# A change to a kernel

A Trainium2 kernel in raw Bass. Each change is traced through the code before it is run; then its result is given, and at the end why.

## The inputs

From the reference program:

~~~python
kernel_name = 'mk_sandwich_d1_jaxref_r8_333c8b'
~~~

The reference program's inputs, by name, type and shape:

~~~text
L0_attn_hidden_states: float32 [2, 1024, 512]
L0_attn_Wq: float32 [512, 4096]
L0_attn_Wk: float32 [512, 1024]
L0_attn_Wv: float32 [512, 1024]
L0_attn_Wo: float32 [4096, 512]
L0_ffn_w1: float32 [1376, 512]
L0_ffn_w2: float32 [1376, 512]
L0_ffn_w3: float32 [512, 1376]
~~~

## The kernel

This version passes the check below. Parts that the changes do not touch are left out, as marked.

~~~python
from contextlib import ExitStack
import numpy as np
import concourse.bass as bass
from concourse import mybir
F32 = mybir.dt.float32
F16 = mybir.dt.float16
BF16 = mybir.dt.bfloat16
ALU = mybir.AluOpType
ACT = mybir.ActivationFunctionType
AX = mybir.AxisListType
P = 128
HID = 512
NC = HID // P
HEADS, KVH = 32, 8
GRP = HEADS // KVH
BATCH, SEQ, WIN = 2, 1024, 64
# ... lines 17 to 24 left out
QW = GRP * P
KVW = 2 * P
WW = QW + KVW + HID
WSCALE = 256.0
# ... lines 29 to 43 left out
class Tile:
    def __init__(self, i, p):
        self.i, self.p = i, p
    def real(self):
        return not isinstance(self.i, int) or 0 <= STEP * self.i + self.p < TURNS
    def back(self, lag):
        q = self.p - lag
        return Tile(self.i + q // STEP, q % STEP) if q // STEP else Tile(self.i, q)
    def count(self):
        return self.i * STEP + (self.p + 1)
def wait_tile(eng, sem, t, back=0):
    v = t.count() - back
    if isinstance(v, int) and v <= 0:
        return
    eng.wait_ge(sem, v)
def turns(eng, last_lag, turn):
    for p in range(STEP):
        turn(Tile(0, p))
    with eng.Fori(1, STEPS) as i:
        for p in range(STEP):
            turn(Tile(i, p))
    for p in range(last_lag):
        turn(Tile(STEPS, p))
def layer(nc, x, wq, wk, wv, wo, wf, cosc, sinc, winmask, causal, cumsum, identc, keepc, dq, out):
# ... lines 68 to 72 left out
    wo_v = wo.rearrange("(k c p) n -> c k p n", p=P, c=GRP)
# ... lines 74 to 77 left out
    with ExitStack() as whole:
# ... lines 79 to 82 left out
        xh = sbw("xh", [P, NC, TILES, P], F16)
        xl = sbw("xl", [P, NC, TILES, P], F16)
        rows = sbw("rows", [P, TILES, HID], F32)
        ident = sbw("ident", [P, P], F32)
        bank = [whole.enter_context(nc.psum_tensor(f"bank{j}", [P, 512], F32)) for j in range(8)]
# ... lines 88 to 94 left out
def attention(nc, sem, bank, rows, xh, xl, ident, stats, x_rows, wq_v, wk_v, wv_v, wo_v, wf_v, wf_p, dq_v, dq_p,
              cosc, sinc, winmask, causal, cumsum, identc, keepc):
    with ExitStack() as ctx:
        def sb(name, shape, dt=F32):
            return ctx.enter_context(nc.sbuf_tensor(name, shape, dt))
        xn = sb("xn", [P, STEP, HID])
        xshift = sb("xshift", [P, TILES])
        cos = sb("cos", [P, 2, STEP, P // 2])
        sin = sb("sin", [P, 2, STEP, 2, P // 2])
        win = sb("win", [P, 2, 512], BF16)
        identb = sb("identb", [P, P], BF16)
        cau = sb("cau", [P, 512], BF16)
        cum = sb("cum", [P, 130])
        cumh = sb("cumh", [P, 130], F16)
        keep = sb("keep", [P, 2])
        raw_qkv = sb("raw_qkv", [P, QW + KVW])
        raw_o = sb("raw_o", [P, HID])
        wh = sb("wh", [P, 8, WW], F16)
        wl = sb("wl", [P, 8, WW], F16)
        qc = sb("qc", [P, 2, 512])
        qs = sb("qs", [P, 2, 512])
        qe = sb("qe", [P, 2, 512])
# ... lines 117 to 123 stand in the diff
        kabs = sb("kabs", [P, 2, P])
        gh = sb("gh", [P, 2, P], F16)
        gl = sb("gl", [P, 2, P], F16)
        ke = sb("ke", [P, 2, P])
        edT = sb("edT", [P, 2, 130])
        kt = sb("kt", [P, 2, P])
# ... lines 130 to 136 stand in the diff
        nkm = sb("nkm", [P, 2, 1])
        ksum = sb("ksum", [P, 2, 1])
        rks = sb("rks", [P, 2, 1])
        qmx = sb("qmx", [P, 2, GRP])
        nqm = sb("nqm", [P, 2, GRP])
        qsum = sb("qsum", [P, 2, GRP])
        rq = sb("rq", [P, 2, GRP])
        pmx = sb("pmx", [P, 2, GRP])
        psm = sb("psm", [P, 2, GRP])
        rp = sb("rp", [P, 2, GRP])
        f_raw = sb("f_raw", [P, NF4_PIECE])
        f_abs = sb("f_abs", [P, NF4_PIECE])
        f_nrm = sb("f_nrm", [P, NF4_PIECE])
        f_max = sb("f_max", [P, 2, NF4_PIECE // BLK])
        f_safe = sb("f_safe", [P, NF4_PIECE // BLK])
        f_rec = sb("f_rec", [P, NF4_PIECE // BLK])
        f_s = sb("f_s", [P, 8, NF4_PIECE])
        f_acc = sb("f_acc", [P, NF4_PIECE])
        f_dq = sb("f_dq", [P, NF4_PIECE])
        PQ, PKV, X0, X1, SC, SM, PO, PW = bank
        kneg = PKV[:, 2 * P:3 * P]
        ked = SM[:, 0:P]
        su = SM[:, 0:P]
# ... lines 160 to 166 stand in the diff
        s = {n: sem("s_" + n) for n in names}
        part_columns = ((0, 256), (256, 512), (512, 768), (QW + KVW, WW))
        def part_of(job, part):
            lo, hi = part_columns[part]
            src = raw_qkv[:, lo:hi] if part < 3 else raw_o[:]
            kind, n = ("wqk", job * 3 + (part + 1)) if part < 3 else ("wo", job + 1)
            return src, lo, hi, s[kind + "_sc"], s[kind + "_hi"], s[kind + "_lo"], n
        x_in = [sem(f"x_in{g}") for g in range(TILES // STEP)]
        x_bank = bank[0:4]
        acc = rows
        t_index = lambda t: t.i % (TILES // STEP)
        block = ctx.enter_context(nc.Block())
        @block.sync
        def _(sp):
            def load_x(g):
                ts = slice(g * STEP, (g + 1) * STEP)
                sp.dma_start(rows[:, ts, :], x_rows[:, ts, :]).then_inc(x_in[g], 16)
            def load_weights(c, k, job):
                if not (isinstance(job, int) and job == 0):
# ... lines 186 to 229 left out
        def _(pool):
            nc.gpsimd.memset(vm[:], 0.0).then_inc(s["z_id"], 1)
            def rotate_q(t):
                r = t.p % 2
                wait_tile(pool, s["qrope_d"], t)
                nc.gpsimd.tensor_tensor(qc[:, r, :], qc[:, r, :], qs[:, r, :], ALU.add).then_inc(s["qrope_p"], 1)
            def rotate_k(t):
                r = t.p % 2
                wait_tile(pool, s["krope_d"], t)
                nc.gpsimd.tensor_tensor(kc[:, r, :], kc[:, r, :], ks[:, r, :], ALU.add).then_inc(s["krope_p"], 1)
            def softmax_q(t):
                r = t.p % 2
                wait_tile(pool, s["rq_d"], t)
                v = qe[:, r, :].rearrange("p (h n) -> p h n", h=GRP)
                nc.gpsimd.tensor_tensor(v, v, rq[:, r, :].unsqueeze(2).to_broadcast([P, GRP, P]),
                                        ALU.mult).then_inc(s["qn_p"], 1)
            def softmax_p(t):
                r = t.p % 2
                wait_tile(pool, s["rp_d"], t)
# ... lines 249 to 254 stand in the diff
                nc.gpsimd.tensor_tensor(wl[:, job % 8, lo:hi], src, wh[:, job % 8, lo:hi], ALU.subtract).then_inc(low, 1)
            def nf4_add(t):
                for k in NF4_STEPS[t.p]:
                    pool.wait_ge(s["f_sd"], t.i * 15 + (k + 1))
                    if k == 1:
                        if not (isinstance(t.i, int) and t.i == 0):
                            pool.wait_ge(s["f_dqd"], t.i)
                        nc.gpsimd.tensor_tensor(f_acc[:], f_s[:, 0, :], f_s[:, 1, :], ALU.add).then_inc(s["f_ad"], 1)
                    elif k > 1:
                        pool.wait_ge(s["f_ad"], t.i * 14 + (k - 1))
                        nc.gpsimd.tensor_tensor(f_acc[:], f_acc[:], f_s[:, k % 8, :], ALU.add).then_inc(s["f_ad"], 1)
            def split_wo(job):
                src, lo, hi, scaled, high, _, n = part_of(job, 3)
                pool.wait_ge(s["raw_b"], (job + 1) * 16)
                nc.gpsimd.tensor_scalar(src, src, WSCALE, None, ALU.mult).then_inc(scaled, 1)
                pool.wait_ge(scaled, n)
                nc.gpsimd.tensor_copy(wh[:, job % 8, lo:hi], src).then_inc(high, 1)
                split_low(job, 3)
            for job in range(NC):
                for part in range(3):
                    split_low(job, part)
                split_wo(job)
# ... lines 277 to 289 stand in the diff
                    split_low(t.i + NC, t.p)
                if isinstance(t.i, int) and t.i == 0:
# ... lines 292 to 298 stand in the diff
                r = t.p % 2
                wait_tile(act, s["kv_done"], t)
# ... lines 301 to 308 stand in the diff
                wait_tile(act, s["nkm_a"], t)
                nc.scalar.activation(ke[:, r, :], PKV[:, 0:P], ACT.Exp, bias=nkm[:, r, :], scale=1.0 / WSCALE,
                                     accum_out=ksum[:, r, :]).then_inc(s["ke_ev"], 1)
                nc.scalar.activation(kabs[:, r, :], PKV[:, 0:P], ACT.Abs, scale=1.0 / WSCALE).then_inc(s["kabs_ev"], 1)
                wait_tile(act, s["kabs_ev"], t)
                nc.scalar.activation(kabs[:, r, :], kabs[:, r, :], ACT.Exp, scale=-1.0).then_inc(s["e1_ev"], 1)
                wait_tile(act, s["e1_ev"], t)
                nc.scalar.activation(kabs[:, r, :], kabs[:, r, :], ACT.Ln, bias=1.0).then_inc(s["l1_ev"], 1)
            def q_exps(t):
                r = t.p % 2
                wait_tile(act, s["qmx_d"], t)
                nc.scalar.activation(nqm[:, r, :], qmx[:, r, :], ACT.Copy, scale=1.0 / WSCALE).then_inc(s["nqm_a"], 1)
                wait_tile(act, s["nqm_a"], t)
                wait_tile(act, s["qrope_d"], t)
                wait_tile(act, s["qsT_done"], t, 2)
                for h in range(GRP):
                    last = nc.scalar.activation(qe[:, r, h * P:(h + 1) * P], PQ[:, h * P:(h + 1) * P], ACT.Exp,
                                                bias=nqm[:, r, h:h + 1], scale=1.0 / WSCALE,
                                                accum_out=qsum[:, r, h:h + 1])
                last.then_inc(s["q_exp"], 1)
            def decays(t):
                r = t.p % 2
                wait_tile(act, s["small_done"], t)
                nc.scalar.activation(krT[:, 1 - r, :], SM[:, 260:260 + WIN], ACT.Copy)
                wait_tile(act, s["sc_done"], t, 1)
                nc.scalar.activation(krT[:, 2 + r, :], SM[:, 260 + WIN:260 + P], ACT.Copy).then_inc(s["krT_ev"], 1)
                wait_tile(act, s["qt_d"], t, 2)
                wait_tile(act, s["sr_d"], t, 1)
                nc.scalar.activation(edT[:, r, :], SM[:, P:P + 130], ACT.Exp)
                nc.scalar.activation(ked, ked, ACT.Exp, scale=-1.0).then_inc(s["dec_ev"], 1)
            def copy_qrT(t):
                wait_tile(act, s["qrT_done"], t)
                wait_tile(act, s["sc_done"], t, 2)
                nc.scalar.activation(qrT[:, t.p % 2].rearrange("p b h n -> p h b n"),
                                     X0[:].rearrange("p (h b n) -> p h b n", h=GRP, b=2), ACT.Copy)\
                    .then_inc(s["qrT_ev"], 1)
            def p_exps(t):
                r = t.p % 2
                wait_tile(act, s["pmx_d"], t)
                wait_tile(act, s["pt_done"], t, 2)
                for j in range(GRP):
                    last = nc.scalar.activation(pr[:, r, j * P:(j + 1) * P], SC[:, j * P:(j + 1) * P], ACT.Exp,
                                                bias=pmx[:, r, j:j + 1],
                                                accum_out=psm[:, r, j:j + 1])
                last.then_inc(s["p_exp"], 1)
# ... lines 354 to 360 stand in the diff
            def nf4_abs(t):
                i = t.i
                if t.p == 0:
                    act.wait_ge(s["f_in"], i * 16 + 16)
                    if isinstance(i, int) and i == 0:
                        act.wait_ge(s["f_rest"], 35)
                    else:
                        act.wait_ge(s["f_maxd"], i)
                    nc.scalar.activation(f_abs[:], f_raw[:], ACT.Abs).then_inc(s["f_absd"], 1)
            def split_high(i, job, part):
                src, lo, hi, scaled, high, _, n = part_of(job, part)
                if part == 0:
                    act.wait_ge(s["raw_a"], (job + 1) * 48)
                if part == 3:
                    act.wait_ge(s["raw_b"], (job + 1) * 16)
                nc.scalar.activation(src, src, ACT.Copy, scale=WSCALE).then_inc(scaled, 1)
                if not (isinstance(i, int) and i <= 0):
                    act.wait_ge(s["q_done"] if part < 3 else s["wo_done"], i * STEP)
                act.wait_ge(scaled, n)
                nc.scalar.activation(wh[:, job % 8, lo:hi], src, ACT.Copy).then_inc(high, 1)
            def copy_o(t):
                wait_tile(act, s["o_done"], t)
                wait_tile(act, s["wo_done"], t, 2)
                nc.scalar.activation(oT[:, t.p % 2].rearrange("p h b n -> p b h n"),
                                     PO[:].rearrange("p (b h n) -> p b h n", b=2, h=GRP), ACT.Copy)\
                    .then_inc(s["oT_ev"], 1)
            def turn(t):
                l1, l2, l3 = t.back(1), t.back(2), t.back(3)
                if l3.real():
                    copy_o(l3)
                if l1.real():
                    q_exps(l1)
                    decays(l1)
                    copy_qrT(l1)
# ... lines 395 to 400 stand in the diff
                    p_exps(l1)
                if t.real():
                    split_high(t.i, t.i + NC, t.p)
                if l1.real():
                    copy_ktT(l1)
            _, _, sd, rs = stats
            def x_deviation(g):
                ts = slice(g * STEP, (g + 1) * STEP)
                act.wait_ge(s["x_var"], g + 1)
                nc.scalar.activation(sd[:, ts], sd[:, ts], ACT.Sqrt).then_inc(s["x_sd"], 1)
            x_deviation(0)
            for g in range(TILES // STEP):
                ts = range(g * STEP, (g + 1) * STEP)
                act.wait_ge(s["x_shift"], g + 1)
                for t in ts:
                    if t >= STEP:
                        act.wait_ge(s["x_turned"], t - STEP + 1)
                    nc.scalar.activation(xn[:, t % STEP, :], rows[:, t, :], ACT.Identity, scale=rs[:, t:t + 1],
                                         bias=xshift[:, t:t + 1]).then_inc(s["x_norm"], 1)
                if g + 1 < TILES // STEP:
                    x_deviation(g + 1)
                for t in ts:
                    act.wait_ge(s["x_turned"], t + 1)
                    nc.scalar.activation(xh[:, :, t, :], x_bank[t % 4][:].rearrange("p (c n) -> p c n", c=NC),
                                         ACT.Copy).then_inc(s["x_hi"], 1)
                for part in range(3):
                    split_high(-1, g, part)
            act.preload_act_table_set("natural_log_exp_and_others")
            turns(act, 3, turn)
        @block.vector
        def _(dve):
            nc.vector.memset(sr[:], 0.0).then_inc(s["sr_d"], 1)
            cos_b = lambda t, n: cos[:, t.i % 2, t.p, :].unsqueeze(1).to_broadcast([P, n, P // 2])
            sin_b = lambda t, half, n: sin[:, t.i % 2, t.p, half, :].unsqueeze(1).to_broadcast([P, n, P // 2])
            def rope(t, src, n, dc, ds, done):
                s4 = src.rearrange("p (h a n) -> p h a n", h=n, a=2)
                d4 = ds.rearrange("p (h a n) -> p h a n", h=n, a=2)
                nc.vector.tensor_tensor(dc.rearrange("p (h n) -> p h n", n=P // 2),
                                        src.rearrange("p (h n) -> p h n", n=P // 2), cos_b(t, 2 * n), ALU.mult)
                nc.vector.tensor_tensor(d4[:, :, 0, :], s4[:, :, 1, :], sin_b(t, 0, n), ALU.mult)
                nc.vector.tensor_tensor(d4[:, :, 1, :], s4[:, :, 0, :], sin_b(t, 1, n), ALU.mult).then_inc(done, 1)
            def use_k(t):
                r = t.p % 2
                wait_tile(dve, s["kv_done"], t)
                nc.vector.tensor_reduce(kmx[:, r, :], PKV[:, 0:P], AX.X, ALU.max, negate=True).then_inc(s["kmx_d"], 1)
                nc.vector.tensor_scalar(kneg, PKV[:, 0:P], 0.0, 1.0 / WSCALE, ALU.min, ALU.mult)\
# ... lines 447 to 452 stand in the diff
                wait_tile(dve, s["kneg_d"], t)
                wait_tile(dve, s["small_done"], t, 2)
                nc.vector.tensor_tensor(gh[:, r, :], kneg, kabs[:, r, :], ALU.subtract)
                nc.vector.tensor_tensor(kneg, kneg, kabs[:, r, :], ALU.subtract).then_inc(s["g_d"], 1)
            def low_decay(t):
                r = t.p % 2
                wait_tile(dve, s["g_d"], t)
                nc.vector.tensor_tensor(gl[:, r, :], kneg, gh[:, r, :], ALU.subtract).then_inc(s["gl_d"], 1)
            def use_q(t):
                r = t.p % 2
                wait_tile(dve, s["q_done"], t)
                nc.vector.tensor_reduce(qmx[:, r, :], PQ[:].rearrange("p (h n) -> p h n", h=GRP), AX.X, ALU.max,
                                        negate=True).then_inc(s["qmx_d"], 1)
                wait_tile(dve, s["qrT_done"], t, 2)
                rope(t, PQ[:], GRP, qc[:, r, :], qs[:, r, :], s["qrope_d"])
            def gla_k(t):
                r = t.p % 2
                wait_tile(dve, s["ke_ev"], t)
                nc.vector.reciprocal(rks[:, r, :], ksum[:, r, :]).then_inc(s["rks_d"], 1)
# ... lines 472 to 474 left out
                nc.vector.scalar_tensor_tensor(out=kt[:, r, :], in0=ke[:, r, :], scalar=rks[:, r, :], in1=ked,
                                               op0=ALU.mult, op1=ALU.mult).then_inc(s["kt_d"], 1)
            def gla_q(t):
# ... lines 478 to 481 left out
                nc.vector.tensor_tensor(qtT[:, r].rearrange("p b h n -> p h b n"),
                                        X0[:].rearrange("p (h b n) -> p h b n", h=GRP, b=2),
                                        edT[:, r, 0:P].rearrange("p (b n) -> p b n", b=2).unsqueeze(1)
                                        .to_broadcast([P, GRP, 2, WIN]), ALU.mult)\
                    .then_inc(s["qt_d"], 1)
            def q_sums(t):
                r = t.p % 2
                wait_tile(dve, s["q_exp"], t)
                wait_tile(dve, s["qn_p"], t, 2)
                nc.vector.reciprocal(rq[:, r, :], qsum[:, r, :]).then_inc(s["rq_d"], 1)
            def p_max(t):
                r = t.p % 2
                wait_tile(dve, s["sc_done"], t)
                nc.vector.tensor_reduce(pmx[:, r, :], SC[:].rearrange("p (h n) -> p h n", h=GRP), AX.X, ALU.max,
                                        negate=True).then_inc(s["pmx_d"], 1)
            def p_sums(t):
                r = t.p % 2
                wait_tile(dve, s["p_exp"], t)
                wait_tile(dve, s["pn_p"], t, 2)
                nc.vector.reciprocal(rp[:, r, :], psm[:, r, :]).then_inc(s["rp_d"], 1)
            def merge(t):
                wait_tile(dve, s["at_done"], t)
                wait_tile(dve, s["pn_p"], t)
                v = pr[:, t.p % 2, :]
                half = lambda a: a.rearrange("p (h n) -> p h n", h=GRP)[:, 0:2, 0:WIN]
                nc.vector.scalar_tensor_tensor(out=half(v), in0=half(X1[:]), scalar=0.0, in1=half(v),
                                               op0=ALU.max, op1=ALU.add)
                nc.vector.scalar_tensor_tensor(out=v[:, 2 * P:], in0=X1[:, 2 * P:], scalar=0.0, in1=v[:, 2 * P:],
                                               op0=ALU.max, op1=ALU.add).then_inc(s["pm_d"], 1)
            def state(t):
                r, nxt = t.p % 2, t.back(-1)
                wait_tile(dve, s["u_done"], t)
                nc.vector.tensor_tensor(su, SM[:, 0:P], sr[:, r, :], ALU.add).then_inc(s["su_d"], 1)
                if not nxt.real():
                    return
                wait_tile(dve, s["dec_ev"], nxt)
                scale = edT[:, 1 - r, P:P + 1]
                if nxt.p == 0:
                    nc.vector.tensor_tensor(em[:, 0, :], scale, keep[:, nxt.i % 2:nxt.i % 2 + 1] if isinstance(nxt.i, int)
                                            else keep[:].unsqueeze(2)[:, nxt.i % 2, :], ALU.mult).then_inc(s["em_d"], 1)
                    dve.wait_ge(s["em_d"], nxt.i)
                    scale = em[:, 0, :]
                wait_tile(dve, s["su_d"], t)
                nc.vector.tensor_scalar(sr[:, 1 - r, :], su, edT[:, r, P - 1:P], scale, ALU.mult, ALU.mult)\
                    .then_inc(s["sr_d"], 1)
            def add_out(t):
# ... lines 528 to 531 left out
                nc.vector.tensor_tensor(a, PW[:], a, ALU.add).then_inc(s["acc_d"], 1)
# ... lines 533 to 542 left out
            def nf4(t):
                i = t.i
                if t.p == 0:
# ... lines 546 to 548 left out
                    nc.vector.tensor_tensor(f_nrm[:].rearrange("p (b n) -> p b n", n=BLK), raw3,
                                            f_rec[:].unsqueeze(2).to_broadcast([P, NF4_PIECE // BLK, BLK]), ALU.mult)\
                        .then_inc(s["f_nrmd"], 1)
                    dve.wait_ge(s["f_nrmd"], i + 1)
                for k in NF4_STEPS[t.p]:
                    if k >= 8:
                        dve.wait_ge(s["f_ad"], i * 14 + max(k - 8, 1))
                    elif not (isinstance(i, int) and i == 0):
                        dve.wait_ge(s["f_ad"], i * 14 - (6 - k if k < 7 else 0))
                    nc.vector.tensor_scalar(f_s[:, k % 8, :], f_nrm[:], float(BOUND[k]), float(DELTA[k]),
                                            ALU.is_gt, ALU.mult).then_inc(s["f_sd"], 1)
            def nf4_end(i):
                dve.wait_ge(s["f_ad"], i * 14 + 14)
                if isinstance(i, int) and i == 0:
                    dve.wait_ge(s["f_rout"], 16)
                else:
                    dve.wait_ge(s["f_out"], i * 16)
                nc.vector.scalar_tensor_tensor(
                    out=f_dq[:].rearrange("p (b n) -> p b n", n=BLK), in0=f_acc[:].rearrange("p (b n) -> p b n", n=BLK),
                    scalar=float(CODE[0]), in1=f_max[:, i % 2, :].unsqueeze(2).to_broadcast([P, NF4_PIECE // BLK, BLK]),
                    op0=ALU.add, op1=ALU.mult).then_inc(s["f_dqd"], 1)
            def turn(t):
# ... lines 571 to 576 stand in the diff
                    nf4_end(t.i - 1)
                if l1.real():
                    gla_k(l1)
                if l2.real():
                    merge(l2)
                if l3.real():
                    add_out(l3)
                if l2.real():
                    state(l2)
                if l1.real():
                    p_max(l1)
                if t.real():
                    log_decay(t)
                    low_decay(t)
                if t.real() and t.p == 0:
                    nf4_blocks(t.i)
                elif t.real():
                    nf4(t)
                if l1.real():
                    p_sums(l1)
                if t.real():
                    use_q(t)
                if l1.real():
                    gla_q(l1)
                if t.real() and t.p == 0:
                    nf4(t)
            def nf4_rest():
                n = NF4_REST
                b = n // BLK
                blocks = lambda a: a[:, 0:n].rearrange("p (b n) -> p b n", n=BLK)
                spread = lambda a: a[:, 0:b].unsqueeze(2).to_broadcast([P, b, BLK])
                done = 0
                def then(ins):
                    nonlocal done
# ... lines 611 to 614 left out
                then(nc.vector.scalar_tensor_tensor(out=f_abs[:, 0:n], in0=f_dq[:, 0:n], scalar=-1.0, in1=f_dq[:, 0:n],
                                                    op0=ALU.mult, op1=ALU.max))
# ... lines 617 to 620 left out
                then(nc.vector.tensor_tensor(blocks(f_nrm), blocks(f_dq), spread(f_rec), ALU.mult))
                then(nc.vector.tensor_scalar(f_acc[:, 0:n], f_nrm[:, 0:n], float(BOUND[0]), float(DELTA[0]),
                                             ALU.is_gt, ALU.mult))
                for k in range(1, 15):
                    then(nc.vector.tensor_scalar(f_abs[:, 0:n], f_nrm[:, 0:n], float(BOUND[k]), float(DELTA[k]),
                                                 ALU.is_gt, ALU.mult))
                    then(nc.vector.tensor_tensor(f_acc[:, 0:n], f_acc[:, 0:n], f_abs[:, 0:n], ALU.add))
                then(nc.vector.scalar_tensor_tensor(out=blocks(f_dq), in0=blocks(f_acc), scalar=float(CODE[0]),
                                                    in1=spread(f_max[:, 1]), op0=ALU.add, op1=ALU.mult))
# ... lines 630 to 641 left out
            def x_scales(g):
# ... lines 643 to 647 left out
                nc.vector.scalar_tensor_tensor(out=xshift[:, ts], in0=mv[:, ts, 0], scalar=-1.0, in1=rs[:, ts],
                                               op0=ALU.mult, op1=ALU.mult).then_inc(s["x_shift"], 1)
            def x_low(g):
                for t in range(g * STEP, (g + 1) * STEP):
                    dve.wait_ge(s["x_hi"], t + 1)
                    nc.vector.tensor_tensor(xl[:, :, t, :], x_bank[t % 4][:].rearrange("p (c n) -> p c n", c=NC),
                                            xh[:, :, t, :], ALU.subtract).then_inc(s["x_lo"], 1)
# ... lines 655 to 663 left out
            nc.vector.tensor_copy(identb[:], ident[:]).then_inc(s["z_id"], 1)
            nc.vector.tensor_copy(win[:], f_s[:, 0:2, :]).then_inc(s["z_id"], 1)
            nc.vector.tensor_copy(cau[:], f_s[:, 2, :]).then_inc(s["z_id"], 1)
# ... lines 667 to 669 left out
            turns(dve, 3, turn)
        @block.tensor
        def _(pe):
            pe.wait_ge(s["id_in"], 16)
            for t in range(TILES):
# ... lines 675 to 677 left out
                for c in range(NC):
                    last = nc.tensor.transpose(x_bank[t % 4][:, c * P:(c + 1) * P], xn[:, t % STEP, c * P:(c + 1) * P],
                                               ident[:])
                last.then_inc(s["x_turned"], 1)
# ... lines 682 to 685 left out
            def decays_and_krT(t):
                r = t.p % 2
                wait_tile(pe, s["gl_d"], t)
                wait_tile(pe, s["krope_p"], t)
                wait_tile(pe, s["ktT_ev"], t, 1)
                for g, start in ((gh, True), (gl, False)):
                    nc.tensor.matmul(SM[:, 0:P], cumh[:, 0:P], g[:, r, :], start=start, stop=not start)
                for g, start in ((gh, True), (gl, False)):
                    nc.tensor.matmul(SM[:, P:P + 130], g[:, r, :], cumh[:], start=start, stop=not start)
                nc.tensor.transpose(SM[:, 260:260 + P], kc[:, r, :], ident[:]).then_inc(s["small_done"], 1)
            def turn_q(t):
                r = t.p % 2
                wait_tile(pe, s["qrope_p"], t)
                wait_tile(pe, s["qt_d"], t, 1)
                for h in range(GRP):
                    last = nc.tensor.transpose(X0[:, h * P:(h + 1) * P], qc[:, r, h * P:(h + 1) * P], ident[:])
                last.then_inc(s["qrT_done"], 1)
            def gla_scores(t):
                r = t.p % 2
                wait_tile(pe, s["qt_d"], t)
# ... lines 706 to 713 stand in the diff
                        j = 2 * b + hp
                        last = nc.tensor.matmul(X1[:, j * P:j * P + keys],
                                                qtT[:, r, b, 2 * hp:2 * hp + 2, :].rearrange("p h n -> p (h n)"),
                                                ktT[:, r, 0:keys], start=False, stop=(j == 3))
                last.then_inc(s["at_done"], 1)
            def project_out(t):
                if t.p == 0:
                    pe.wait_ge(s["wo_lo"], t.i + NC)
                wait_tile(pe, s["oT_ev"], t)
                wait_tile(pe, s["acc_d"], t, 1)
                sl = slot(t)
                for h in range(GRP):
                    for k, w in enumerate((wh, wl)):
                        last = nc.tensor.matmul(PW[:], oT[:, t.p % 2, h].rearrange("p b n -> p (b n)"),
                                                w[:, sl + h, QW + KVW:WW],
                                                start=(h == 0 and k == 0), stop=(h == GRP - 1 and k == 1))
                last.then_inc(s["wo_done"], 1)
            def project(t, dst, lo, hi, done):
                sl = slot(t)
                n = 0
                for c in range(NC):
                    for a, w in ((xh, wh), (xh, wl), (xl, wh)):
                        av = a[:].rearrange("p c (g q) n -> p c g q n", q=STEP)[:, c, t_index(t), t.p, :]
                        last = nc.tensor.matmul(dst, av, w[:, sl + c, lo:hi], start=(n == 0), stop=(n == 3 * NC - 1))
                        n += 1
                last.then_inc(done, 1)
# ... lines 740 to 742 left out
            def project_kv(t):
                if t.p == 0:
                    pe.wait_ge(s["wqk_lo"], (t.i + NC) * 3)
                wait_tile(pe, s["kabs_ev"], t, 1)
                wait_tile(pe, s["gl_d"], t, 1)
                project(t, PKV[:, 0:KVW], QW, QW + KVW, s["kv_done"])
            def scores(t):
# ... lines 750 to 753 left out
                nc.tensor.matmul(SC[:], identb[:], win[:, 1, :] if t.p else win[:, t.i % 2, :], start=True, stop=False)
                low = 1 - r
                for b in range(2):
                    high = 2 + r if b else 3 - r
                    keys = krT[:, low:high + 1:high - low, :]
                    for hp in range(2):
                        j = 2 * b + hp
                        last = nc.tensor.matmul(SC[:, j * P:(j + 1) * P],
                                                qrT[:, r, b, 2 * hp:2 * hp + 2, :].rearrange("p h n -> p (h n)"), keys,
                                                start=False, stop=(j == 3))
                last.then_inc(s["sc_done"], 1)
            def probabilities(t):
                r = t.p % 2
                wait_tile(pe, s["pm_d"], t)
                for j in range(GRP):
                    last = nc.tensor.transpose(X1[:, j * P:(j + 1) * P], pr[:, r, j * P:(j + 1) * P], ident[:])
                last.then_inc(s["pt_done"], 1)
            def inter_and_update(t):
                r = t.p % 2
                wait_tile(pe, s["sr_d"], t)
                wait_tile(pe, s["oT_ev"], t, 1)
                nc.tensor.matmul(PO[:], sr[:, r, :], qtT[:, r].rearrange("p b h n -> p (b h n)"), start=True, stop=False)
                if t.back(-1).real():
                    wait_tile(pe, s["kt_d"], t.back(-1))
                nc.tensor.matmul(SM[:, 0:P], kt[:, r, :], va[:, t.p, :], start=True, stop=True).then_inc(s["u_done"], 1)
            def qsT_and_ktT(t):
                r = t.p % 2
                wait_tile(pe, s["qn_p"], t)
                wait_tile(pe, s["qrT_ev"], t)
                for h in range(GRP):
                    last = nc.tensor.transpose(X0[:, h * P:(h + 1) * P], qe[:, r, h * P:(h + 1) * P], ident[:])
                last.then_inc(s["qsT_done"], 1)
                wait_tile(pe, s["kt_d"], t)
                wait_tile(pe, s["sr_d"], t)
# ... lines 788 to 798 stand in the diff
                if t.real():
                    project_kv(t)
                if l1.real():
                    decays_and_krT(l1)
                if l3.real():
                    project_out(l3)
                if l2.real():
                    gla_scores(l2)
                if l1.real():
                    turn_q(l1)
                if l2.real():
                    inter_and_update(l2)
                    probabilities(l2)
                if l1.real():
                    scores(l1)
                if t.real():
                    project_q(t)
                if l1.real():
                    qsT_and_ktT(l1)
                if l2.real():
                    output(l2)
            turns(pe, 3, turn)
def ffn(nc, sem, bank, rows, xh, xl, ident, stats, x_rows, out_rows, dq):
    with ExitStack() as ctx:
        def sb(name, shape, dt=F32):
            return ctx.enter_context(nc.sbuf_tensor(name, shape, dt))
        w12h = sb("w12h", [P, NC, 2 * FFN], F16)
        w12l = sb("w12l", [P, NC, 2 * FFN], F16)
        w3h = sb("w3h", [P, FC, HID], F16)
        w3l = sb("w3l", [P, FC, HID], F16)
# ... lines 829 to 836 left out
        hh = sb("hh", [P, 2, 512], F16)
        hl = sb("hl", [P, 2, 512], F16)
# ... lines 839 to 857 left out
        before = [("w12", j) for j in (0, shared, shared + 1)] + [("x", t) for t in range(STEP)]
# ... lines 859 to 870 left out
        place = {item: n for n, item in enumerate(items)}
# ... lines 872 to 890 left out
        with nc.Block() as block:
# ... lines 892 to 940 left out
            def _(pe):
                def turn(item):
# ... lines 943 to 952 left out
                    for c in range(NC):
                        rows_in = src[c].shape[0]
                        last = nc.tensor.transpose(dst[:, c, :], src[c], ident[0:rows_in, 0:rows_in])
                    last.then_inc(r["turned"], 1)
                def hidden(g, c):
                    n = width(c)
                    todo = within[c] if first(g) else []
                    for dst, off, free, done in ((G, 0, "sg", "gate"), (U, FFN, "hf", "up")):
# ... lines 961 to 966 left out
                        for d in range(NC):
                            for a, ww in ((xh, w12h), (xl, w12h), (xh, w12l)):
                                x4 = a[:].rearrange("p c (g q) n -> p c g (q n)", q=STEP)[:, d, g, :]
                                last = nc.tensor.matmul(dst[0:n, :], ww[:, d, off + c * P:off + c * P + n], x4,
                                                        start=(k == 0), stop=(k == 3 * NC - 1))
                                k += 1
                            if k == 3 * NC:
                                last.then_inc(f[done], 1)
                            if todo:
                                turn(todo[0])
                                todo = todo[1:]
                def down(g, c):
# ... lines 979 to 985 left out
                    for q in range(STEP):
                        for k, (a, ww) in enumerate(((hh, w3h), (hh, w3l), (hl, w3h))):
                            last = nc.tensor.matmul(Y[q][:], a[0:n, c % 2, q * P:(q + 1) * P], ww[0:n, c, :],
                                                    start=(c == 0 and k == 0), stop=(c == FC - 1 and k == 2))
                        if c == FC - 1 and q < STEP - 1:
                            last.then_inc(f["yq"], 1)
                    last.then_inc(f["y"], 1)
# ... lines 993 to 998 left out
                for item in before:
                    turn(item)
                groups(pe, group)
            @block.scalar
            def _(act):
                def high(item):
                    act.wait_ge(r["turned"], place[item] + 1)
                    _, src, hi, _ = shown(item)
                    nc.scalar.activation(hi, src, ACT.Copy, scale=1.0 if item[0] == "x" else WSCALE)\
# ... lines 1008 to 1012 left out
                def normalise(kind, tiles):
                    act.wait_ge(r[kind + "_shift"], 2 if tiles[0] >= STEP else 1)
                    for t in tiles:
                        if kind == "new" and t >= STEP:
                            act.wait_ge(r["turned"], place[("x", t - STEP)] + 1)
                        nc.scalar.activation(xn[:, t % STEP, :] if kind == "new" else rows[:, t, :], rows[:, t, :],
                                             ACT.Identity, scale=norms[kind][3][:, t:t + 1],
                                             bias=shift[kind][:, t:t + 1]).then_inc(r["xn" if kind == "new" else "z"], 1)
                def group(g):
                    for c in range(FC):
# ... lines 1023 to 1028 left out
                        nc.scalar.activation(sg[0:n, c % 2, :], G[0:n, :], ACT.Silu, scale=1.0 / WSCALE)\
# ... lines 1030 to 1041 left out
                        nc.scalar.activation(hh[0:n, c % 2, :], hf[0:n, c % 2, :], ACT.Copy).then_inc(f["hh"], 1)
# ... lines 1043 to 1045 left out
                    for q in range(1, STEP, 2):
                        after(act, f_out[q], 16, g, 0)
                        nc.scalar.activation(yo[:, q, :], Y[q][:], ACT.Identity, scale=yrs[:, q:q + 1],
# ... lines 1049 to 1060 left out
            def _(dve):
                def low(item):
                    dve.wait_ge(r["high"], place[item] + 1)
                    _, src, hi, lo = shown(item)
                    if item[0] == "x":
                        nc.vector.tensor_tensor(lo, src, hi, ALU.subtract).then_inc(r["low"], 1)
                    else:
                        nc.vector.scalar_tensor_tensor(out=lo, in0=src, scalar=WSCALE, in1=hi,
                                                       op0=ALU.mult, op1=ALU.subtract).then_inc(r["low"], 1)
                def statistics(kind, g):
# ... lines 1071 to 1080 left out
                    eps = EPS * WSCALE * WSCALE if kind == "att" else EPS
                    nc.vector.tensor_scalar(sd[:, g * STEP:(g + 1) * STEP], mv[:, g * STEP:(g + 1) * STEP, 1], eps, None,
                                            ALU.add).then_inc(r[kind + "_var"], 1)
                def scales(kind, lo, hi):
# ... lines 1085 to 1090 left out
                    nc.vector.scalar_tensor_tensor(out=shift[kind][:, ts], in0=mv[:, ts, 0], scalar=-1.0, in1=rs[:, ts],
                                                   op0=ALU.mult, op1=ALU.mult).then_inc(r[kind + "_shift"], 1)
                def group(g):
                    for c in range(FC):
# ... lines 1095 to 1103 left out
                        nc.vector.scalar_tensor_tensor(out=hf[0:n, c % 2, :], in0=U[0:n, :],
                                                       scalar=HSCALE / WSCALE, in1=sg[0:n, c % 2, :],
                                                       op0=ALU.mult, op1=ALU.mult).then_inc(f["hf"], 1)
# ... lines 1107 to 1119 left out
                    nc.vector.tensor_scalar(ysd[:, :], ymv[:, :, 1], EPS * (WSCALE * HSCALE) ** 2, None, ALU.add)\
# ... lines 1121 to 1125 left out
                    nc.vector.scalar_tensor_tensor(out=ysh[:, :], in0=ymv[:, :, 0], scalar=-1.0, in1=yrs[:, :],
                                                   op0=ALU.mult, op1=ALU.mult).then_inc(f["shift"], 1)
                    for n, q in enumerate(range(0, STEP, 2)):
                        after(dve, f_out[q], 16, g, 0)
                        nc.vector.tensor_scalar(yo[:, q, :], Y[q][:], ymv[:, q, 0:1], yrs[:, q:q + 1],
                                                ALU.subtract, ALU.mult).then_inc(f["z"], 1)
                    for n, q in enumerate(range(0, STEP, 2)):
# ... lines 1133 to 1148 left out
            def _(pool):
# ... lines 1150 to 1155 left out
                def group(g):
                    for c in range(FC):
# ... lines 1158 to 1160 left out
                        nc.gpsimd.tensor_tensor(hl[0:n, c % 2, :], hf[0:n, c % 2, :], hh[0:n, c % 2, :], ALU.subtract)\
# ... lines 1162 to 1164 left out
                    for n, q in enumerate(range(1, STEP, 2)):
# ... lines 1166 to 1169 left out
def constants():
# ... lines 1171 to 1174 left out
    fold = np.float32(np.sqrt(ATT_SCALE) / WSCALE)
# ... lines 1176 to 1178 left out
    a = np.arange(P)[:, None] % WIN
    slot = np.arange(P)[None, :]
    win = np.zeros((P, 2, 2, 2, P), np.float32)
    c0 = np.where(slot < WIN, slot + WIN, slot - WIN)
    c1 = slot
    for ver in range(2):
        for b, c in enumerate((c0, c1)):
            ok = (a + WIN - c >= 0) & (a + WIN - c <= WIN)
            if ver == 0 and b == 0:
                ok = ok & (c >= WIN)
            win[:, ver, b, :, :] = np.where(ok, 0.0, MASKED)[:, None, :]
    win = np.ascontiguousarray(win.reshape(P, 2, 512))
    n = np.arange(P)[:, None] % WIN
    cau = np.zeros((P, 2, 2, P), np.float32)
    for b in range(2):
        cau[:, b] = np.where(n + b * WIN >= slot, 0.0, -3e38)[:, None, :]
    cau = np.ascontiguousarray(cau.reshape(P, 512))
# ... lines 1196 to 1204 left out
    return {"cosc": cos, "sinc": sin, "winmask": win, "causal": cau, "cumsum": cum,
# ... lines 1206 to 1221 left out
~~~

## The check

Each version is built for the chip and then run in the instruction-level simulator with its race detector on. The run must end, and the outputs must be finite and agree with the reference within bounds. A version can fail by a data race, a semaphore race, a deadlock, NaN or inf, wrong values, a read of memory that it has not written, or a refusal by the build. The simulator fills memory that was never written with NaN and refuses most reads of bytes that still belong to an earlier tile.

## Change 1, to the kernel above

~~~diff
--- before.py
+++ after.py
@@ -117,7 +117,9 @@
         qrT = sb("qrT", [P, 2, 2, GRP, WIN])
         qtT = sb("qtT", [P, 2, 2, GRP, WIN])
         pr = sb("pr", [P, 2, 512])
-        pa = sb("pa", [P, 2, 512])
+        pa = sb("pa", [P, 512])
+        pah = sb("pah", [P, 2, 512], F16)
+        pal = sb("pal", [P, 2, 512], F16)
         oT = sb("oT", [P, 2, GRP, 2, WIN], BF16)
         kc = sb("kc", [P, 2, P])
         ks = sb("ks", [P, 2, P])
@@ -130,7 +132,8 @@
         ktT = sb("ktT", [P, 2, P])
         krT = sb("krT", [P, 4, WIN])
         va = sb("va", [P, 4, P])
-        vm = sb("vm", [P, 4, P])
+        vs = sb("vs", [P, 4, 2, P], F16)
+        vm = sb("vm", [P, 4, 2, P], F16)
         sr = sb("sr", [P, 2, P])
         em = sb("em", [P, 2, 1])
         kmx = sb("kmx", [P, 2, 1])
@@ -160,7 +163,7 @@
         names = """q_done kv_done small_done qrT_done at_done sc_done pt_done u_done qsT_done ktT_done o_done
             wo_done v_ev ke_ev e1_ev l1_ev q_exp dec_ev krT_ev qrT_ev p_exp ktT_ev oT_ev
             kmx_d nkm_a kabs_ev kneg_d krope_d g_d gl_d rks_d kt_d qmx_d nqm_a qrope_d rq_d qt_d pmx_d
-            rp_d pm_d pa_ev su_d em_d sr_d acc_d qrope_p krope_p qn_p pn_p
+            rp_d pm_d vl_d vm_ev pal_p pa_ev su_d em_d sr_d acc_d qrope_p krope_p qn_p pn_p
             wqk_sc wqk_hi wqk_lo wo_sc wo_hi wo_lo raw_a raw_b consts z_id
             x_st x_mv x_var x_sd x_rs x_shift x_norm x_turned x_hi x_lo zeroed id_in
             f_in f_absd f_maxd f_safed f_recd f_nrmd f_sd f_ad f_dqd f_out f_rin f_rest f_rout""".split()
@@ -249,6 +252,10 @@
                 v = pr[:, r, :].rearrange("p (h n) -> p h n", h=GRP)
                 nc.gpsimd.tensor_tensor(v, v, rp[:, r, :].unsqueeze(2).to_broadcast([P, GRP, P]),
                                         ALU.mult).then_inc(s["pn_p"], 1)
+            def low_pa(t):
+                wait_tile(pool, s["pa_ev"], t)
+                nc.gpsimd.tensor_tensor(pal[:, t.p % 2, :], pa[:], pah[:, t.p % 2, :], ALU.subtract)\
+                    .then_inc(s["pal_p"], 1)
             def split_low(job, part):
                 src, lo, hi, _, high, low, n = part_of(job, part)
                 pool.wait_ge(high, n)
@@ -277,13 +284,16 @@
             def clear(g):
                 nc.gpsimd.memset(acc[:, g * STEP:(g + 1) * STEP, :], 0.0).then_inc(s["zeroed"], 1)
             def turn(t):
-                l1 = t.back(1)
+                l1, l2 = t.back(1), t.back(2)
                 if l1.real():
                     rotate_q(l1)
                 if t.real():
                     rotate_k(t)
                 if l1.real():
                     softmax_q(l1)
+                if l2.real():
+                    low_pa(l2)
+                if l1.real():
                     nf4_add(l1)
                     softmax_p(l1)
                 if t.real():
@@ -292,7 +302,7 @@
                     for g in ((0, 1), (2,), (3,), ())[t.p]:
                         clear(g)
             pool.wait_ge(s["x_norm"], TILES)
-            turns(pool, 1, turn)
+            turns(pool, 2, turn)
         @block.scalar
         def _(act):
             def k_exps(t):
@@ -301,8 +311,7 @@
                 wait_tile(act, s["krope_d"], t)
                 wait_tile(act, s["o_done"], t, 3)
                 nc.scalar.activation(va[:, t.p, :], PKV[:, P:2 * P], ACT.Copy, scale=0.5 / WSCALE)
-                nc.scalar.activation(vm[0:WIN, t.p, :], PKV[0:WIN, P:2 * P], ACT.Copy, scale=0.5 / WSCALE)
-                nc.scalar.activation(vm[WIN:P, (t.p + 1) % 4, :], PKV[WIN:P, P:2 * P], ACT.Copy, scale=0.5 / WSCALE)\
+                nc.scalar.activation(vs[:, t.p, 0, :], PKV[:, P:2 * P], ACT.Copy, scale=0.5 / WSCALE)\
                     .then_inc(s["v_ev"], 1)
                 wait_tile(act, s["kmx_d"], t)
                 nc.scalar.activation(nkm[:, r, :], kmx[:, r, :], ACT.Copy, scale=1.0 / WSCALE).then_inc(s["nkm_a"], 1)
@@ -354,7 +363,13 @@
             def copy_pa(t):
                 wait_tile(act, s["pt_done"], t)
                 wait_tile(act, s["o_done"], t, 2)
-                nc.scalar.activation(pa[:, t.p % 2, :], X1[:], ACT.Copy).then_inc(s["pa_ev"], 1)
+                wait_tile(act, s["pal_p"], t, 1)
+                nc.scalar.activation(pa[:], X1[:], ACT.Copy)
+                nc.scalar.activation(pah[:, t.p % 2, :], X1[:], ACT.Copy).then_inc(s["pa_ev"], 1)
+            def shift_v(t):
+                wait_tile(act, s["vl_d"], t)
+                nc.scalar.activation(vm[0:WIN, t.p], vs[0:WIN, t.p], ACT.Copy)
+                nc.scalar.activation(vm[WIN:P, (t.p + 1) % 4], vs[WIN:P, t.p], ACT.Copy).then_inc(s["vm_ev"], 1)
             def copy_ktT(t):
                 wait_tile(act, s["ktT_done"], t)
                 nc.scalar.activation(ktT[:, t.p % 2, :], SM[:, 0:P], ACT.Copy).then_inc(s["ktT_ev"], 1)
@@ -395,6 +410,7 @@
                 if t.real():
                     k_exps(t)
                     nf4_abs(t)
+                    shift_v(t)
                 if l2.real():
                     copy_pa(l2)
                 if l1.real():
@@ -447,6 +463,11 @@
                     .then_inc(s["kneg_d"], 1)
                 wait_tile(dve, s["small_done"], t, 2)
                 rope(t, PKV[:, 0:P], 1, kc[:, r, :], ks[:, r, :], s["krope_d"])
+            def low_v(t):
+                wait_tile(dve, s["v_ev"], t)
+                nc.vector.scalar_tensor_tensor(out=vs[:, t.p, 1, :], in0=PKV[:, P:2 * P], scalar=0.5 / WSCALE,
+                                               in1=vs[:, t.p, 0, :], op0=ALU.mult, op1=ALU.subtract)\
+                    .then_inc(s["vl_d"], 1)
             def log_decay(t):
                 r = t.p % 2
                 wait_tile(dve, s["l1_ev"], t)
@@ -571,6 +592,8 @@
                 l1, l2, l3 = t.back(1), t.back(2), t.back(3)
                 if t.real():
                     use_k(t)
+                if t.real():
+                    low_v(t)
                 if l1.real():
                     q_sums(l1)
                 if t.p == 1 and not (isinstance(t.i, int) and t.i == 0):
@@ -706,8 +729,9 @@
                 wait_tile(pe, s["ktT_ev"], t)
                 wait_tile(pe, s["pa_ev"], t, 1)
                 half = lambda a: a.rearrange("p (h n) -> p h n", h=GRP)[:, 0:2, 0:WIN]
+                own = lambda a: a.rearrange("p (h n) -> p h n", h=GRP)[:, 2:4, WIN:P]
                 nc.tensor.matmul(half(X1[:]), identb[:], half(cau[:]), start=True, stop=False)
-                nc.tensor.matmul(X1[:, 2 * P:], identb[:], cau[:, 2 * P:], start=False, stop=False)
+                nc.tensor.matmul(own(X1[:]), identb[:], own(cau[:]), start=False, stop=False)
                 for b in range(2):
                     keys = (b + 1) * WIN
                     for hp in range(2):
@@ -788,11 +812,12 @@
                 nc.tensor.transpose(SM[:, 0:P], kt[:, r, :], ident[:]).then_inc(s["ktT_done"], 1)
             def output(t):
                 r = t.p % 2
-                wait_tile(pe, s["pa_ev"], t)
-                wait_tile(pe, s["v_ev"], t)
-                for b, v in enumerate((vm, va)):
-                    last = nc.tensor.matmul(PO[:, b * 256:(b + 1) * 256], v[:, t.p, :], pa[:, r, b * 256:(b + 1) * 256],
-                                            start=False, stop=(b == 1))
+                wait_tile(pe, s["pal_p"], t)
+                wait_tile(pe, s["vm_ev"], t)
+                for b, v in enumerate((vm, vs)):
+                    for k, (j, a) in enumerate(((0, pah), (1, pah), (0, pal))):
+                        last = nc.tensor.matmul(PO[:, b * 256:(b + 1) * 256], v[:, t.p, j, :],
+                                                a[:, r, b * 256:(b + 1) * 256], start=False, stop=(b == 1 and k == 2))
                 last.then_inc(s["o_done"], 1)
             def turn(t):
                 l1, l2, l3 = t.back(1), t.back(2), t.back(3)
~~~

### Trace

1. The hunks in order.
- `pa` shrinks to one [P, 512] fp32 buffer; `pah` and `pal` are new fp16 [P, 2, 512].
- `vs` is new; `vm` becomes [P, 4, 2, P] fp16.
- New semaphores: `vl_d`, `vm_ev`, `pal_p`.
- Pool gains `low_pa`, which writes `pal` from `pa` and `pah`.
- Pool `turn` calls `low_pa(l2)` after `softmax_q(l1)`; the drain lag rises from 1 to 2.
- `k_exps` writes `vs[:, t.p, 0, :]` from PKV in place of the two `vm` copies and keeps `v_ev`.
- `copy_pa` waits on `pal_p`, then writes `pa` and `pah` from X1; `shift_v` copies `vs` into `vm`.
- ScalarE `turn` calls `shift_v(t)`.
- VectorE gains `low_v`, reading PKV and `vs[..., 0, :]`, writing `vs[..., 1, :]`.
- VectorE `turn` calls `low_v(t)` after `use_k(t)`.
- `gla_scores` narrows its second mask matmul to `own(X1)`.
- `output` waits on `pal_p` and `vm_ev` and issues six fp16 matmuls into PO.

2. Space and operands. Per partition: `pa` loses 2048 bytes, `pah` and `pal` add 4096, `vs` adds 2048, `vm` stays at 2048. Net growth is 4096 bytes; the total cannot be formed. `low_pa` has SBUF operands only, `low_v` one PSUM input, and each `output` matmul pairs fp16 with fp16 over 256 columns. `shift_v` uses equal partition ranges on both sides, starting at 0 and 64. These operands are legal.

3. Who reads PKV after `kv_done(t)`? ScalarE `k_exps`:
`wait_tile(act, s["krope_d"], t)`,
the `va` copy, the `vs` copy with `.then_inc(s["v_ev"], 1)`,
`wait_tile(act, s["kmx_d"], t)`, the `nkm` copy, `wait_tile(act, s["nkm_a"], t)`,
`activation(ke[:, r, :], PKV[:, 0:P], ACT.Exp, ...)` and `activation(kabs[:, r, :], PKV[:, 0:P], ACT.Abs, ...)`.
Before the change, the `krope_d` wait put VectorE's reduce, `kneg` write and rope ahead of every ScalarE access. VectorE's next PKV access was `log_decay`, behind `l1_ev`, which follows the Abs through `kabs_ev` and `e1_ev`. The two engines took the bank in turns.

4. Does `low_v` fit into that order? Its only wait is `wait_tile(dve, s["v_ev"], t)`, and it then reads `PKV[:, P:2 * P]` on all 128 partitions. Tile (0, 0): `v_ev` reaches 1 when the `vs` copy completes. VectorE, already waiting after `use_k`, starts `low_v`. ScalarE meanwhile passes `kmx_d >= 1`, met since `use_k` began, runs the one-column `nkm` copy, passes `nkm_a >= 1` and reads `PKV[:, 0:P]` twice. The Exp and Abs do not wait on `vl_d`; the first ScalarE wait on it is in `shift_v`, after all of `k_exps` and `nf4_abs`. `low_v` waits on neither `ke_ev` nor `kabs_ev`; VectorE meets `ke_ev(t)` only in `gla_k` one turn later. A middle tile, count 7, has the same pair with `v_ev >= 7`, and so does the last tile.

5. Is a read beside a read in different columns harmful? Columns 0 to 127 and 128 to 255 both lie in `bank[1]`, one [P, 512] fp32 bank. The Trainium skill, page "PSUM — Partial Sum Buffer", states that any two of the engines on one bank and quadrant collide, a ScalarE read with a VectorE read included and at disjoint columns too, with wrong data for readers. The `low_v` read and the Exp/Abs reads are therefore an unordered bank conflict, present from the first tile.

6. Does the next projection overwrite V early? `project_kv(t)` waits `kabs_ev` and `gl_d` of the tile before. `low_v(t)` precedes `log_decay(t)` on VectorE, which waits `l1_ev`, and `low_decay(t)` waits `g_d` before incrementing `gl_d`. The VectorE queue is strict FIFO, so `gl_d(t)` stands behind the `low_v(t)` read.

7. The single `pa`. `copy_pa` at count n waits `pal_p >= n - 1`: count 1 skips, count 2 waits for 1. The Pool read of the earlier tile has completed before the overwrite. `low_pa` waits `pa_ev(t)`, carried by the `pah` copy issued after the `pa` copy. `pah` slot r is guarded by `wait_tile(act, s["o_done"], t, 2)`, and `pal` slot r inherits that through `pa_ev`.

8. `vs` and `vm` slots. `k_exps` at count n waits `o_done >= n - 3`. It rewrites `vs` slot `t.p`, last read by `output(n - 4)`. `shift_v(n)` writes the upper half of slot `(t.p + 1) % 4`, last read by `output(n - 3)`, which the same wait covers. `output(n)` waits `vm_ev >= n`, which follows `vl_d(n)` and `v_ev(n)`, so both halves of `vs` and `vm` are written. The upper half of `vm` slot 0 at the first tile comes from `memset(vm[:], 0.0)`, counted on `z_id`; the lines waiting on `z_id` are left out.

9. Deadlock? Pool turn T: `softmax_q(T-1)`, `low_pa(T-2)`, `softmax_p(T-1)`. `pa_ev(T-2)` needs `pt_done(T-2)`, hence `merge(T-2)`, which needs `pn_p(T-2)` from the previous Pool turn and `at_done(T-2)`. ScalarE reaches `copy_pa(T-2)` after `shift_v(T)`, which needs `vl_d(T)`. `low_v(T)` needs `v_ev(T)`, which ScalarE gives after `copy_o(T-3)`, `q_exps`, `decays` and `copy_qrT` of T-1. Those need `qmx_d`, `qrope_d`, `gl_d` of T-1 and `sr_d >= count(T-1) - 1`, all from earlier VectorE turns. They also need TensorE to pass `project_out(T-3)`, waiting `acc_d` of T-4, and `turn_q(T-1)`, waiting `qrope_p(T-1)` at the head of Pool turn T. None of these needs VectorE work after `low_v(T)`. With lag 2 the Pool drain reaches `low_pa` of the last tile, so `pal_p` attains the count `output` needs. No cycle appears.

10. The narrowed mask. `half` covers columns 0 to 63 and 128 to 191 with `start=True`, which clears the written-bits of the whole bank. `own` covers 320 to 383 and 448 to 511. Scores j = 2, 3 write 256 to 383 and 384 to 511. On 256 to 319 and 384 to 447 the bits are clear, so the scores overwrite. There `n + WIN >= slot` holds for every slot below 64, so the dropped mask was 0. On the `own` columns they accumulate onto the mask. `merge` reads `X1[:, 2 * P:]`, fully written, with unchanged values.

11. Values in `output`. The terms are high·high, low·high and high·low; the dropped low·low term is near 2^-22 relative. PO was started over all 512 columns by `inter_and_update` with `start=True`, so the six matmuls accumulate. Accuracy should hold.

12. Weighing. Slots, counts, mask and precision close on printed lines. One fault stands: `low_v` reads bank PKV behind `v_ev` only, while ScalarE's Exp and Abs read the same bank with no wait on `vl_d`. The missing order exists on every schedule from tile (0, 0), and both engines are released by the same `v_ev` event. The forecast is a data race in the form of a PSUM bank conflict; a pass remains possible should the detector let two reads of disjoint columns go.

Verdict before the run: it fails with a data race (chance of passing: 27 in 100).

### Result

The version failed with a data race.

~~~text
PsumBankConflict: PSUM bank conflict (core 0): Activation READ(bank1) and the earlier DVE READ(bank1) both use PSUM bank 1, partitions 0-31, and nothing orders them: the earlier instruction is DVE instruction #107 and engine Activation is only synchronized with DVE instructions through #106.
Prior Instruction I-1489 : DVE TensorScalarPtr wait:S[s_v_ev]>=1 out=[dt.float16@vs_set+128:[[1024, 128], [1, 128]]] in=[dt.float32@bank1_set+128:[[512, 128], [1, 128]], 0.001953125, dt.float16@vs_set:[[1024, 128], [1, 128]]] op0=AluOpType.mult reverse0=False op1=AluOpType.subtract reverse1=False apply_transpose=False is_tensor_scalar_addr=False is_scalar_tensor_tensor=True is_tensor_tensor_scan=False negate_second_output=False  update:S[s_vl_d]++1
Current Instruction I-776 : ACT Activation wait:S[s_nkm_a]>=1 out=[dt.float32@ke_set:[[256, 128], [1, 128]], dt.float32@ksum_set:[[2, 128], [1, 1]]] in=[dt.float32@bank1_set:[[512, 128], [1, 128]], dt.float32@nkm_set:[[2, 128], [1, 1]], 0.00390625, 0] func=ActivationFunctionType.Exp  update:S[s_ke_ev]++1
~~~

## Trying a fix

Steps 4 and 5 found it: DVE #107 is `low_v` released by `s_v_ev>=1`, Activation I-776 is the Exp released by `s_nkm_a>=1`, both reading bank 1 at partitions 0-31. ScalarE must observe `vl_d` before its Exp and Abs; waiting there keeps `low_v` whole.

~~~diff
--- before.py
+++ after.py
@@ -317,4 +317,5 @@
                 nc.scalar.activation(nkm[:, r, :], kmx[:, r, :], ACT.Copy, scale=1.0 / WSCALE).then_inc(s["nkm_a"], 1)
                 wait_tile(act, s["nkm_a"], t)
+                wait_tile(act, s["vl_d"], t)
                 nc.scalar.activation(ke[:, r, :], PKV[:, 0:P], ACT.Exp, bias=nkm[:, r, :], scale=1.0 / WSCALE,
                                      accum_out=ksum[:, r, :]).then_inc(s["ke_ev"], 1)
~~~

The Exp and Abs now follow `low_v(t)`, and VectorE returns to the bank only in `log_decay`, behind `l1_ev`. `low_v(t)` needs just `v_ev(t)`, signalled earlier in `k_exps`, so the wait closes no cycle, and no space is added. What remains is a fault hidden behind the first, such as the mixed written-bits under the narrowed mask or fp16 accuracy. Those looked sound in the trace, so a pass is likely. Chance of passing: 87 in 100.

The patched version stopped with an error in the simulator.

~~~text
RuntimeError: I-2357: start=False matmul into bank3 accumulates into some of its elements and overwrites others (their has_written bits differ): an earlier matmul of the group wrote a different footprint
~~~

### A second try, on top of the first

The first fault is gone, and another that it hid now shows. Bank3 is `X1`. In `gla_scores`, `half` starts the bank and sets the bits of columns 0 to 63 and 128 to 191; the new `own` sets only 320 to 383 and 448 to 511. Score j=2 then writes 256 to 383 in one `start=False` matmul: it overwrites 256 to 319, whose bits are clear, and accumulates on 320 to 383. Score j=3 has the same split at 448. I-2357 is likely j=2, the first of the two. Step 10 judged the values but missed this refusal. The narrowed `own` line set it off. A repair can give each score one uniform footprint. Splitting both scores would add matmuls, so the mask over `X1[:, 2 * P:]` is restored; the fp16 split stays.

~~~diff
--- before.py
+++ after.py
@@ -731,7 +731,6 @@
                 wait_tile(pe, s["pa_ev"], t, 1)
                 half = lambda a: a.rearrange("p (h n) -> p h n", h=GRP)[:, 0:2, 0:WIN]
-                own = lambda a: a.rearrange("p (h n) -> p h n", h=GRP)[:, 2:4, WIN:P]
                 nc.tensor.matmul(half(X1[:]), identb[:], half(cau[:]), start=True, stop=False)
-                nc.tensor.matmul(own(X1[:]), identb[:], own(cau[:]), start=False, stop=False)
+                nc.tensor.matmul(X1[:, 2 * P:], identb[:], cau[:, 2 * P:], start=False, stop=False)
                 for b in range(2):
                     keys = (b + 1) * WIN
~~~

With bits set on 256 to 511, scores j=2 and j=3 accumulate throughout, and j=0 and j=1 cover exactly the `half` columns, as in the passing kernel. The six `output` matmuls write PO halves inside the 512 columns that `inter_and_update` started, so the same refusal should not arise there. Waits and space are unchanged. The remaining risk is a later fault in the `pa`, `vs` and `vm` slots or in accuracy, which the first two runs may not have reached. Chance of passing: 88 in 100.

The patched version passed the check.

The run confirms that both refusals are gone and values agree; it was not run on a chip. The wait on `vl_d` cures the bank conflict, giving up any overlap of `low_v` with Exp and Abs. The restored mask takes the narrowing back; by the values of step 10 it computes the same scores, so this part only meets the demand of the check. "VectorE returns to the bank only in `log_decay`" is false: `low_decay` uses `kneg` too, behind `g_d`. "ScalarE must observe `vl_d`" is too strong: `low_v` could wait on `kabs_ev` instead.

## Why change 1 failed

The rule comes from the message and from the Trainium skill, page "PSUM — Partial Sum Buffer": two engines may not use one bank and quadrant unordered, read against read and disjoint columns included. Before the change, `krope_d` put VectorE's accesses ahead of ScalarE's, and `l1_ev` held `log_decay` until after them. A chip would be harmed when the reads overlap: the page reports an error status and wrong data for colliding readers (not run here).

The second fault has another rule, taken from the simulator's message: in this kernel a `start=False` matmul may not accumulate into some of its elements and overwrite others. Before the change, the mask over `X1[:, 2 * P:]` set the bits under the whole of scores j=2 and j=3. The same page describes adding or overwriting element by element according to the bit, so the values argued in step 10 agree with it; the refusal concerns the uneven footprint, and no run shows a wrong value from it.

The trace in hindsight. Steps 4 and 5 decided the first result. It settles the doubt of step 12: the check does refuse two reads of disjoint columns in one bank. Step 12 also says that both engines are released by the same `v_ev` event, which is false: ScalarE signals `v_ev` and never waits on it in `k_exps`, and the message shows the Exp released by `s_nkm_a>=1`. Step 12 counted the mask as closed, yet the run after the first fix stopped there: step 10 followed the values and saw that the bits differed, without asking whether one matmul may meet both kinds. Step 8 left the `z_id` wait open on left-out lines, and step 2 could not form the space total; the build was accepted, so space held. The patched version passed with the slots, counts and fp16 products of steps 7 to 9 and 11 unchanged.

To carry over. When a change adds a VectorE or ScalarE access to a PSUM bank that another engine also uses, list every access of the other engine to the same quadrants of the bank, reads and other columns included, and check that a wait orders the new access against each of them, not only against the producer of the new operand. When a change narrows a matmul that sets written-bits, check that each later `start=False` matmul finds its bits all set or all clear, since the simulator refused a mix here even where the values would be right.
